# A change to a kernel

A Trainium2 kernel in Tile for eight cores. Each change is traced through the code before it is run; then its result is given, and at the end why.

## The inputs

From the reference program:

~~~python
kernel_name = 'mk_conv_attn_hybrid_d2_conv_nchw128_04632b'
def setup_float32(seed: int = 0):
    np.random.seed(seed)
    _w = jnp.asarray
    def _rec_inputs():
        import jax
        import jax.numpy as jnp
        _gk = jax.random.key(0)
        x = -0.0005207 + 1.001 * jax.random.normal(jax.random.fold_in(_gk, 1), (4, 128, 64, 64), jnp.float32)
        return x
    x = _rec_inputs()
    def _L0_conv_setup():
        import jax, jax.numpy as jnp
        import numpy as np
        B, C, H, W = (4, 128, 64, 64)
        MEDIA_C = 64
        key = jax.random.key(0)
        ks = jax.random.split(key, 5)
        return {'x': jax.random.normal(ks[0], (B, C, H, W), dtype=jnp.float32), 'wq': jax.random.normal(ks[1], (MEDIA_C, C), dtype=jnp.float32) * (1.0 / np.sqrt(C)), 'wk': jax.random.normal(ks[2], (MEDIA_C, C), dtype=jnp.float32) * (1.0 / np.sqrt(C)), 'wv': jax.random.normal(ks[3], (MEDIA_C, C), dtype=jnp.float32) * (1.0 / np.sqrt(C)), 'wo': jax.random.normal(ks[4], (C, MEDIA_C), dtype=jnp.float32) * (1.0 / np.sqrt(MEDIA_C))}
    _L0_conv_all = _L0_conv_setup()
    _L0_conv_in = {k: v for k, v in _L0_conv_all.items() if k in ('wq', 'wk', 'wv', 'wo', )}
    del _L0_conv_all
    def _L1_attn_setup():
        import jax, jax.numpy as jnp
        import numpy as np
        B, T, C = (4, 4096, 128)
        key = jax.random.key(0)
        k1, k2, k3, k4 = jax.random.split(key, 4)
        x = jax.random.normal(k1, (B, T, C), dtype=jnp.float32)
        Wq = jax.random.normal(k2, (C, C), dtype=jnp.float32) * C ** (-0.5)
        Wk = jax.random.normal(k3, (C, C), dtype=jnp.float32) * C ** (-0.5)
        Wv = jax.random.normal(k4, (C, C), dtype=jnp.float32) * C ** (-0.5)
        return {'x': x, 'Wq': Wq, 'Wk': Wk, 'Wv': Wv}
    _L1_attn_all = _L1_attn_setup()
    _L1_attn_in = {k: v for k, v in _L1_attn_all.items() if k in ('Wq', 'Wk', 'Wv', )}
    del _L1_attn_all
    def _L1_ffn_setup():
        import jax, jax.numpy as jnp
        import numpy as np
        BN_EPS = 1e-05
        key = jax.random.key(0)
        k1, k2, k3 = jax.random.split(key, 3)
        B, T, I, H = (64, 2048, 128, 128)
        x = jax.random.normal(k1, (B, T, I), dtype=jnp.float32)
        W = jax.random.normal(k2, (H, I), dtype=jnp.float32) * (1.0 / np.sqrt(I))
        V = jnp.linalg.qr(jax.random.normal(k3, (H, H), dtype=jnp.float32))[0]
        gamma = jnp.ones((H,), dtype=jnp.float32)
        beta = jnp.zeros((H,), dtype=jnp.float32)
        return {'x': x, 'W': W, 'V': V, 'gamma': gamma, 'beta': beta}
    _L1_ffn_all = _L1_ffn_setup()
    _L1_ffn_in = {k: v for k, v in _L1_ffn_all.items() if k in ('W', 'V', 'gamma', 'beta', )}
    del _L1_ffn_all
    return {
        "x": x,
        "L0_conv_wq": _L0_conv_in["wq"],
        "L0_conv_wk": _L0_conv_in["wk"],
        "L0_conv_wv": _L0_conv_in["wv"],
        "L0_conv_wo": _L0_conv_in["wo"],
        "L1_attn_Wq": _L1_attn_in["Wq"],
        "L1_attn_Wk": _L1_attn_in["Wk"],
        "L1_attn_Wv": _L1_attn_in["Wv"],
        "L1_ffn_W": _L1_ffn_in["W"],
        "L1_ffn_V": _L1_ffn_in["V"],
        "L1_ffn_gamma": _L1_ffn_in["gamma"],
        "L1_ffn_beta": _L1_ffn_in["beta"],
    }
def setup_inputs():
    return {k: jnp.asarray(v).astype(jnp.bfloat16) for k, v in setup_float32(0).items()}
~~~

## The kernel

This version passes the check below. Lines that stand in the diff are not repeated here, as marked.

~~~python
# ... lines 1 to 3 stand in the diff
from concourse.libnrt import (
    PhysicalAddress,
    get_dma_mask_from_physical,
    logical_to_physical_core_id,
)
from concourse.masks import make_identity
BF = mybir.dt.bfloat16
F32 = mybir.dt.float32
ACT = mybir.ActivationFunctionType
ALU = mybir.AluOpType
AX = mybir.AxisListType
ET = mybir.EngineType
# ... lines 16 to 23 stand in the diff
    base = arm.logical - arm.logical % 8
    phys = logical_to_physical_core_id(base + rank, arm.node_id_4, trn_type="TRN2")
    pa = PhysicalAddress.from_phys(phys, arm.pa.node_id)
    mask = get_dma_mask_from_physical(arm.pa.phys, phys)
    return pa.pnc, pa.rid, mask
def kernel(tc: tile.TileContext, ins: dict, outs: list) -> None:
    nc = tc.nc
    x = ins["x"]
    out = outs[0]
    V, S, T, P, Y = nc.vector, nc.scalar, nc.tensor, nc.gpsimd, nc.sync
    groups = [list(range(8))]
# ... lines 35 to 40 stand in the diff
        const = es.enter_context(tc.tile_pool(name="const", bufs=1))
        big = es.enter_context(tc.tile_pool(name="big", bufs=1))
        work = es.enter_context(tc.tile_pool(name="work", bufs=2))
        ppool = es.enter_context(tc.tile_pool(name="pp", bufs=4))
# ... lines 45 to 51 stand in the diff
        xa = big.tile([128, 4096], BF, name="xa")
        xr = x[:, :, :, :].rearrange("b c (s p hh) w -> b p c s (hh w)", p=2, hh=2)
        xf = x[:, :, :, :].rearrange("b c h w -> b c (h w)")
        def load_own(q):
            Y.dma_start(
                out=xo[:, 4 * q : 4 * q + 4, :],
                in_=xr[bass.ds(bat, 1), bass.ds(par, 1), :, 4 * q : 4 * q + 4, :],
            )
        def load_all(a, b):
            Y.dma_start(out=xa[:, a:b], in_=xf[bass.ds(bat, 1), :, a:b])
# ... lines 62 to 68 stand in the diff
            load_own(q)
        Wq = const.tile([128, 128], BF, name="Wq")
        Wk = const.tile([128, 128], BF, name="Wk")
        Wv = const.tile([128, 128], BF, name="Wv")
        Wf = const.tile([128, 128], BF, name="Wf")
        Vf = const.tile([128, 128], BF, name="Vf")
        gam = const.tile([128, 1], BF, name="gam")
        bet = const.tile([128, 1], BF, name="bet")
        ident = const.tile([128, 128], BF, name="ident")
        identf = const.tile([128, 128], F32, name="identf")
        make_identity(nc, ident[:])
        make_identity(nc, identf[:])
# ... lines 81 to 89 stand in the diff
        P.dma_start(out=Wf[:], in_=ins["L1_ffn_W"][:, :])
# ... lines 91 to 113 stand in the diff
        G2 = big.tile([128, 2048], BF, name="G2")
        t1 = big.tile([128, 16, 128], F32, name="t1")
        own = [big.tile([128, PAY], BF, name=f"own{q}") for q in range(4)]
# ... lines 117 to 153 stand in the diff
                    jb = 8 * g + k
# ... lines 155 to 166 stand in the diff
                tr_w(WkT[:], Wk[:], 128, 128)
                ps = psM.tile([128, 128], F32, name="m")
                T.matmul(ps[:], lhsT=WqT[:], rhs=WkT[:], start=True, stop=True)
# ... lines 170 to 364 stand in the diff
                                   op0=ALU.add, op1=ALU.subtract)
# ... lines 366 to 419 stand in the diff
~~~

## The check

Each version is built for the chip and then run in the instruction-level simulator with its race detector on. The run must end, and the outputs must be finite and agree with the reference within bounds. A version can fail by a data race, a semaphore race, a deadlock, NaN or inf, wrong values, a read of memory that it has not written, or a refusal by the build. The simulator fills memory that was never written with NaN and refuses most reads of bytes that still belong to an earlier tile. Tile gives a tile its slot at its first write; tiles of one tag take their slots in the order in which the code first writes them, while other ready work may be reordered; a deadlock over slots is found when the kernel is built.

## Change 1, to the kernel above

~~~diff
--- before.py
+++ after.py
@@ -1,3 +1,4 @@
+import numpy as np
 import concourse.bass as bass
 import concourse.tile as tile
 from concourse import mybir
@@ -16,8 +17,8 @@
 WARM = 12
 CH = 4
 SHIFT0 = 16.0
-NEG = -1.0e30
 PAY = 512 + 4 * 129
+LAG = 2
 def input_shard_spec():
     return {}
 def _target(arm, rank):
@@ -35,6 +36,10 @@
     pid = Y.partition_id()
     par = Y.snap(pid % 2)
     bat = Y.snap(pid // 2)
+    vpid = V.partition_id()
+    vpar = V.snap(vpid % 2)
+    vnot = V.snap((vpid + 1) % 2)
+    vhalf = V.snap((vpid % 2) * 2)
     from contextlib import ExitStack
     es = ExitStack()
     with es:
@@ -45,7 +50,7 @@
         wk = const.tile([64, 128], BF, name="wk")
         wq = const.tile([64, 128], BF, name="wq")
         wv = const.tile([64, 128], BF, name="wv")
-        wo = const.tile([128, 64], BF, name="wo")
+        wo = const.tile([128, 128], BF, name="wo")
         S.dma_start(out=wk[:], in_=ins["L0_conv_wk"][:, :])
         S.dma_start(out=wq[:], in_=ins["L0_conv_wq"][:, :])
         xo = big.tile([128, 16, 128], BF, name="xo")
@@ -62,7 +67,8 @@
         load_own(0)
         load_all(0, 1024)
         S.dma_start(out=wv[:], in_=ins["L0_conv_wv"][:, :])
-        S.dma_start(out=wo[:], in_=ins["L0_conv_wo"][:, :])
+        S.dma_start(out=wo[:, 0:64], in_=ins["L0_conv_wo"][:, :])
+        V.memset(wo[:, 64:128], 0.0)
         load_all(1024, 2560)
         load_all(2560, 4096)
         for q in range(1, 4):
@@ -81,9 +87,8 @@
         parf = const.tile([128, 1], F32, name="parf")
         pidx = const.tile([128, 1], mybir.dt.int32, name="pidx")
         mown = const.tile([128, 128], BF, name="mown")
-        moth = const.tile([128, 128], BF, name="moth")
         mhalf = const.tile([128, 4], F32, name="mhalf")
-        ones8 = const.tile([8, 1], F32, name="ones8")
+        sel = const.tile([16, 2], F32, name="sel")
         P.dma_start(out=Wq[:], in_=ins["L1_attn_Wq"][:, :])
         P.dma_start(out=Wk[:], in_=ins["L1_attn_Wk"][:, :])
         P.dma_start(out=Wv[:], in_=ins["L1_attn_Wv"][:, :])
@@ -91,23 +96,19 @@
         P.dma_start(out=Vf[:], in_=ins["L1_ffn_V"][:, :])
         P.dma_start(out=gam[:], in_=ins["L1_ffn_gamma"][:].rearrange("(p o) -> p o", o=1))
         P.dma_start(out=bet[:], in_=ins["L1_ffn_beta"][:].rearrange("(p o) -> p o", o=1))
-        P.memset(mown[:], 0.0)
+        P.memset(mown[:], 1.0)
         P.affine_select(
-            out=mown[:], in_=mown[:], compare_op=ALU.is_ge, fill=NEG, base=0,
+            out=mown[:], in_=mown[:], compare_op=ALU.is_ge, fill=0.0, base=0,
             pattern=[[1, 128]], channel_multiplier=-1,
         )
         V.memset(mhalf[:], -0.5)
-        V.memset(ones8[:], 1.0 / 8.0)
-        import numpy as np
+        tabs = nc.inline_tensor(np.tile(np.eye(2, dtype=np.float32) / 8.0, (8, 1)), name="seltab")
+        Y.dma_start(out=sel[:], in_=tabs[:, :])
         tab = nc.inline_tensor(
             np.repeat(np.array([[0.0], [1.0]], dtype=np.float32), 128, axis=0).reshape(2, 128, 1),
             name="partab",
         )
         Y.dma_start(out=parf[:], in_=tab[bass.ds(par, 1), :, :])
-        moth_f = const.tile([128, 1], F32, name="moth_f")
-        V.tensor_scalar(out=moth_f[:], in0=parf[:], scalar1=-NEG, scalar2=NEG, op0=ALU.mult, op1=ALU.add)
-        V.memset(moth[:], 1.0)
-        V.tensor_scalar(out=moth[:], in0=moth[:], scalar1=moth_f[:], scalar2=None, op0=ALU.mult)
         v1 = big.tile([128, 32, 65], BF, name="v1")
         V.memset(v1[:, :, 64:65], 1.0)
         G = big.tile([128, 2048], BF, name="G")
@@ -117,37 +118,39 @@
         oth = [big.tile([128, PAY], BF, name=f"oth{q}") for q in range(4)]
         for q in range(4):
             P.memset(own[q][:, 512:].rearrange("p (b d) -> p b d", d=129)[:, :, 128:129], 1.0)
-        t2T = big.tile([128, 16, 128], BF, name="t2T")
-        wx = big.tile([128, 16, WARM + 128], BF, name="wx")
-        ys = big.tile([128, 16, 128], BF, name="ys")
-        st6 = big.tile([128, 4, 6], F32, name="st6")
-        rows = big.tile([8, 256], F32, name="rows")
-        halo_o = big.tile([128, 16, WARM], BF, name="halo_o")
-        halo_i = big.tile([128, 17, WARM], BF, name="halo_i")
+        agp = [big.tile([128, 4, 128], BF, name=f"agp{q}") for q in range(2)]
+        for q in range(2):
+            P.memset(agp[q][:, :, 64:128], 0.0)
+        sto = big.tile([128, 4, 2, 2, 256], BF, name="sto")
+        stx = big.tile([128, 2, 2, 2, 256], BF, name="stx")
+        wxn = big.tile([128, WARM + 2048], BF, name="wxn")
+        t2n = big.tile([128, 2048], BF, name="t2n")
+        ys = big.tile([128, 2048], BF, name="ys")
+        st6 = big.tile([128, 8, 6], F32, name="st6")
+        rows = big.tile([16, 128], F32, name="rows")
         Dall = big.tile([128, 32], F32, name="Dall")
-        gath = big.tile([128, 8, 2048], BF, name="gath")
-        outc = big.tile([128, 2048], BF, name="outc")
-        V.memset(halo_i[:], 0.0)
+        gat = [big.tile([128, 8, 512], BF, name=f"gat{g}") for g in range(4)]
+        outc = [big.tile([128, 512], BF, name=f"outc{g}") for g in range(4)]
+        coll = es.enter_context(
+            tc.collective(
+                replica_groups=groups,
+                shared_outs=[o[:] for o in oth] + [rows[:], stx[:]] + [g[:] for g in gat],
+                sems=10,
+            )
+        )
         with (
             tc.psum_pool(name="psS", bufs=2) as psS,
             tc.psum_pool(name="psA", bufs=1) as psA,
             tc.psum_pool(name="psM", bufs=2) as psM,
         ):
-            at_ps = psM.tile([128, 128], F32, name="m")
-            T.matmul(at_ps[:], lhsT=wk[:], rhs=wq[:], start=True, stop=True)
-            AT = const.tile([128, 128], BF, name="AT")
-            V.tensor_copy(out=AT[:], in_=at_ps[:])
             def g_chunk(q):
                 ps = psM.tile([128, 512], F32, name="m")
                 T.matmul(ps[:], lhsT=AT[:], rhs=xo[:, 4 * q : 4 * q + 4, :], start=True, stop=True)
                 V.tensor_copy(out=G[:, 512 * q : 512 * q + 512], in_=ps[:])
-            g_chunk(0)
             def tr_w(dst, src, rows, cols):
                 ps = psM.tile([128, 128], F32, name="m")
                 T.matmul(ps[:cols, :rows], lhsT=src, rhs=ident[:rows, :rows], start=True, stop=True)
                 V.tensor_copy(out=dst, in_=ps[:cols, :rows])
-            wvT = const.tile([128, 64], BF, name="wvT")
-            tr_w(wvT[:], wv[:], 64, 128)
             def v_group(g):
                 ps = psM.tile([128, 8, 64], F32, name="m")
                 for k in range(8):
@@ -155,12 +158,14 @@
                     T.matmul(ps[:, k, :], lhsT=xa[:, jb * 128 : jb * 128 + 128], rhs=wvT[:],
                              start=(k == 0), stop=True, skip_group_check=True)
                 V.tensor_copy(out=v1[:, 8 * g : 8 * g + 8, 0:64], in_=ps[:])
-            woT = const.tile([64, 128], BF, name="woT")
+            AT = const.tile([128, 128], BF, name="AT")
+            wvT = const.tile([128, 64], BF, name="wvT")
+            woT = const.tile([128, 128], BF, name="woT")
             A2T = const.tile([128, 128], BF, name="A2T")
             WfT = const.tile([128, 128], BF, name="WfT")
             VfT = const.tile([128, 128], BF, name="VfT")
             def late_weights():
-                tr_w(woT[:], wo[:], 128, 64)
+                tr_w(woT[:], wo[:], 128, 128)
                 WqT = work.tile([128, 128], BF, name="WqT")
                 WkT = work.tile([128, 128], BF, name="WkT")
                 tr_w(WqT[:], Wq[:], 128, 128)
@@ -170,195 +175,241 @@
                 V.tensor_copy(out=A2T[:], in_=ps[:])
                 tr_w(WfT[:], Wf[:], 128, 128)
                 tr_w(VfT[:], Vf[:], 128, 128)
-            def transp4(src, dst, ps_name="m", rows=128):
-                ps = psM.tile([128, 512], F32, name=ps_name)
-                for k in range(4):
-                    T.matmul(ps[:rows, 128 * k : 128 * k + 128], lhsT=src[:, k, :], rhs=ident[:],
+            def transp(src, dst, nb):
+                ps = psM.tile([128, 512], F32, name="m")
+                for k in range(nb):
+                    T.matmul(ps[:, 128 * k : 128 * k + 128], lhsT=src[:, k, :], rhs=ident[:],
                              start=(k == 0), stop=True, skip_group_check=True)
-                V.tensor_copy(out=dst, in_=ps[:rows, :])
-            def layernorm(src, dst):
+                V.tensor_copy(out=dst, in_=ps[:, : 128 * nb])
+            def layernorm(src, dst, nb):
                 s6 = work.tile([128, 4, 6], F32, name="s6")
                 mv = work.tile([128, 4, 2], F32, name="mv")
-                for k in range(4):
+                for k in range(nb):
                     V.bn_stats(out=s6[:, k, :], in_=src[:, k, :])
-                for k in range(4):
+                for k in range(nb):
                     V.bn_aggr(out=mv[:, k, :], in_=s6[:, k, :])
                 ve = work.tile([128, 4], F32, name="ve")
-                V.tensor_scalar(out=ve[:], in0=mv[:, :, 1], scalar1=1e-5, scalar2=None, op0=ALU.add)
+                V.tensor_scalar(out=ve[:, 0:nb], in0=mv[:, 0:nb, 1], scalar1=1e-5, scalar2=None, op0=ALU.add)
                 rs = work.tile([128, 4], F32, name="rs")
-                P.tensor_tensor(out=rs[:], in0=ve[:], in1=mhalf[:], op=ALU.pow)
-                for k in range(4):
+                P.tensor_tensor(out=rs[:, 0:nb], in0=ve[:, 0:nb], in1=mhalf[:, 0:nb], op=ALU.pow)
+                for k in range(nb):
                     V.tensor_scalar(out=dst[:, k, :], in0=src[:, k, :], scalar1=mv[:, k, 0:1],
                                     scalar2=rs[:, k : k + 1], op0=ALU.subtract, op1=ALU.mult)
             accs = {}
+            now = [0.0]
+            queue = []
+            def later(delay, fn):
+                queue.append((now[0] + delay, fn))
+            def run_due(flush=False):
+                while queue and (flush or queue[0][0] <= now[0]):
+                    queue.pop(0)[1]()
+            def send_own(q):
+                for arm in tc.SwitchCoreId([ET.Pool], n=256):
+                    rank = arm.logical % 8
+                    pnc, rid, mask = _target(arm, rank ^ 1)
+                    coll.remote_dma(oth[q][:], own[q][:], remote_sem=coll.sems[q], pid=pnc,
+                                    routing_id=rid, dma_engine_mask=mask)
+            def wait_own(q):
+                coll.wait_inc(coll.sems[q], 16, acquire=[oth[q][:]])
             def l0_end(q):
                 acc = accs.pop(q)
                 D = Dall[:, 4 * q : 4 * q + 4]
                 V.tensor_copy(out=D, in_=acc[:, :, 64])
                 r = work.tile([128, 4], F32, name="r")
                 V.reciprocal(out=r[:], in_=D)
-                ag = work.tile([128, 4, 64], BF, name="ag")
-                V.tensor_tensor(out=ag[:], in0=acc[:, :, 0:64],
+                ag = agp[q % 2]
+                V.tensor_tensor(out=ag[:, :, 0:64], in0=acc[:, :, 0:64],
                                 in1=r[:].unsqueeze(2).broadcast_to([128, 4, 64]), op=ALU.mult)
-                agT = work.tile([64, 512], BF, name="agT")
-                transp4(ag, agT[:], rows=64)
-                ps = psM.tile([128, 4, 128], F32, name="m")
-                for k in range(4):
-                    T.matmul(ps[:, k, :], lhsT=agT[:, 128 * k : 128 * k + 128], rhs=woT[:],
-                             start=(k == 0), stop=False, skip_group_check=True)
-                    T.matmul(ps[:, k, :], lhsT=xo[:, 4 * q + k, :], rhs=ident[:],
-                             start=False, stop=True, skip_group_check=True)
-                tt = t1[:, 4 * q : 4 * q + 4, :]
-                V.tensor_copy(out=tt, in_=ps[:])
+                agT = work.tile([128, 512], BF, name="agT")
                 n = work.tile([128, 4, 128], BF, name="n")
-                layernorm(tt, n)
-                transp4(n, own[q][:, 0:512])
-                pv = psM.tile([128, 4, 128], F32, name="m")
-                for k in range(4):
-                    T.matmul(pv[:, k, :], lhsT=own[q][:, 128 * k : 128 * k + 128], rhs=Wv[:],
-                             start=(k == 0), stop=True, skip_group_check=True)
-                V.tensor_copy(out=own[q][:, 512:].rearrange("p (b d) -> p b d", d=129)[:, :, 0:128], in_=pv[:])
-                pg = psM.tile([128, 512], F32, name="m")
-                T.matmul(pg[:], lhsT=A2T[:], rhs=own[q][:, 0:512], start=True, stop=True)
-                V.tensor_copy(out=G2[:, 512 * q : 512 * q + 512], in_=pg[:])
-            pend = []
-            def l0_av(q, t, pt):
-                if t == 0:
-                    accs[q] = psA.tile([128, 4, 65], F32, name=f"acc{q % 2}")
-                acc = accs[q]
-                for jj in range(2):
+                def st1():
+                    transp(ag, agT[:], 4)
+                def st2():
+                    ps = psM.tile([128, 4, 128], F32, name="m")
                     for k in range(4):
-                        T.matmul(acc[:, k, :], lhsT=pt[:, jj, 128 * k : 128 * k + 128],
-                                 rhs=v1[:, 2 * t + jj, :],
-                                 start=(t == 0 and jj == 0 and k == 0), stop=(t == 15 and jj == 1),
-                                 skip_group_check=True)
-                if t == 15:
-                    l0_end(q)
+                        T.matmul(ps[:, k, :], lhsT=agT[:, 128 * k : 128 * k + 128], rhs=woT[:],
+                                 start=(k == 0), stop=False, skip_group_check=True)
+                        T.matmul(ps[:, k, :], lhsT=xo[:, 4 * q + k, :], rhs=ident[:],
+                                 start=False, stop=True, skip_group_check=True)
+                    tt = t1[:, 4 * q : 4 * q + 4, :]
+                    V.tensor_copy(out=tt, in_=ps[:])
+                    layernorm(tt, n, 4)
+                def st3():
+                    transp(n, own[q][:, 0:512], 4)
+                def st4():
+                    pv = psM.tile([128, 4, 128], F32, name="m")
+                    for k in range(4):
+                        T.matmul(pv[:, k, :], lhsT=own[q][:, 128 * k : 128 * k + 128], rhs=Wv[:],
+                                 start=(k == 0), stop=True, skip_group_check=True)
+                    V.tensor_copy(out=own[q][:, 512:].rearrange("p (b d) -> p b d", d=129)[:, :, 0:128],
+                                  in_=pv[:])
                     send_own(q)
-            coll = es.enter_context(
-                tc.collective(replica_groups=groups, shared_outs=[o[:] for o in oth] + [rows[:], halo_i[:], gath[:]], sems=7)
-            )
-            def send_own(q):
-                for arm in tc.SwitchCoreId([ET.Pool], n=256):
-                    rank = arm.logical % 8
-                    pnc, rid, mask = _target(arm, rank ^ 1)
-                    coll.remote_dma(oth[q][:], own[q][:], remote_sem=coll.sems[q], pid=pnc,
-                                    routing_id=rid, dma_engine_mask=mask)
-                coll.wait_inc(coll.sems[q], 16, acquire=[oth[q][:]])
-            for q in range(4):
-                for t in range(16):
-                    ps = psS.tile([128, 2, 512], F32, name="s")
+                def st5():
+                    pg = psM.tile([128, 512], F32, name="m")
+                    T.matmul(pg[:], lhsT=A2T[:], rhs=own[q][:, 0:512], start=True, stop=True)
+                    V.tensor_copy(out=G2[:, 512 * q : 512 * q + 512], in_=pg[:])
+                later(1.0, st1)
+                later(2.2, st2)
+                later(6.6, st3)
+                later(7.8, st4)
+                later(8.4, st5)
+            SC = 128.0 ** -0.5
+            def l1_end(q, h):
+                A = accs[q][h]
+                D = Dall[:, 16 + 4 * q + 2 * h : 16 + 4 * q + 2 * h + 2]
+                r = work.tile([128, 2], F32, name="r2")
+                V.reciprocal(out=r[:], in_=A[:, :, 128])
+                t2 = work.tile([128, 2, 128], F32, name="t2")
+                for k in range(2):
+                    V.scalar_tensor_tensor(out=t2[:, k, :], in0=A[:, k, 0:128],
+                                           scalar=r[:, k : k + 1], in1=t1[:, 4 * q + 2 * h + k, :],
+                                           op0=ALU.mult, op1=ALU.add)
+                V.tensor_copy(out=D, in_=A[:, :, 128])
+                n = work.tile([128, 2, 128], BF, name="n2")
+                layernorm(t2, n, 2)
+                t2b = work.tile([128, 2, 128], BF, name="t2b")
+                P.tensor_copy(out=t2b[:], in_=t2[:])
+                nT = work.tile([128, 256], BF, name="nT")
+                def st1():
+                    transp(n, nT[:], 2)
+                def st2():
+                    pw = psM.tile([128, 256], F32, name="m")
+                    T.matmul(pw[:], lhsT=WfT[:], rhs=nT[:], start=True, stop=True)
+                    V.bn_stats(out=st6[:, 2 * q + h, :], in_=pw[:])
+                    V.tensor_copy(out=sto[:, q, h, 0, :], in_=pw[:])
+                def st3():
+                    transp(t2b, sto[:, q, h, 1, :], 2)
+                later(3.2, st1)
+                later(4.2, st2)
+                later(4.8, st3)
+            def l0_steps():
+                for q in range(4):
+                    for t in range(16):
+                        yield ("0", q, t)
+            def l1_steps():
+                for q in range(4):
+                    for kq in range(q + 1):
+                        for kb in range(4):
+                            yield ("1", q, kq, kb)
+            def emit_s(st):
+                ps = psS.tile([128, 2, 512], F32, name="s")
+                pt = ppool.tile([128, 2, 512], BF, name="pt")
+                if st[0] == "0":
+                    _, q, t = st
                     for jj in range(2):
                         jb = 2 * t + jj
                         T.matmul(ps[:, jj, :], lhsT=xa[:, jb * 128 : jb * 128 + 128],
                                  rhs=G[:, 512 * q : 512 * q + 512], start=True, stop=True)
-                    pt = ppool.tile([128, 2, 512], BF, name="pt")
                     S.activation(out=pt[:], in_=ps[:], func=ACT.Exp, bias=-SHIFT0, scale=1.0)
+                    now[0] += 0.91
                     if q == 0 and t % 4 == 0:
                         v_group(t // 4)
-                    if q == 0 and t == 12:
+                    if q == 0 and t == 10:
                         late_weights()
                     if t == 8 and q < 3:
                         g_chunk(q + 1)
-                    pend.append((q, t, pt))
-                    if len(pend) > 2:
-                        l0_av(*pend.pop(0))
-            for a in pend:
-                l0_av(*a)
-            pend.clear()
-            SC = 128.0 ** -0.5
-            def l1_end(q):
-                A = accs.pop(q)
-                D = Dall[:, 16 + 4 * q : 16 + 4 * q + 4]
-                for h in range(2):
-                    V.tensor_copy(out=D[:, 2 * h : 2 * h + 2], in_=A[h][:, :, 128])
-                r = work.tile([128, 4], F32, name="r")
-                V.reciprocal(out=r[:], in_=D)
-                t2 = work.tile([128, 4, 128], F32, name="t2")
-                for k in range(4):
-                    V.scalar_tensor_tensor(out=t2[:, k, :], in0=A[k // 2][:, k % 2, 0:128],
-                                           scalar=r[:, k : k + 1], in1=t1[:, 4 * q + k, :],
-                                           op0=ALU.mult, op1=ALU.add)
-                t2b = work.tile([128, 4, 128], BF, name="t2b")
-                P.tensor_copy(out=t2b[:], in_=t2[:])
-                n = work.tile([128, 4, 128], BF, name="n")
-                layernorm(t2, n)
-                nT = work.tile([128, 512], BF, name="nT")
-                transp4(n, nT[:])
-                pw = psM.tile([128, 4, 128], F32, name="m")
-                T.matmul(pw[:], lhsT=WfT[:], rhs=nT[:], start=True, stop=True)
-                V.bn_stats(out=st6[:, q, :], in_=pw[:].rearrange("p a b -> p (a b)"))
-                V.tensor_copy(out=wx[:, 4 * q : 4 * q + 4, WARM:], in_=pw[:])
-                P.tensor_copy(out=halo_o[:, 4 * q : 4 * q + 4, :], in_=wx[:, 4 * q : 4 * q + 4, 128:])
-                transp4(t2b, t2T[:, 4 * q : 4 * q + 4, :])
-            def l1_av(q, src, sb, d, pt, first, last):
-                if first:
-                    accs[q] = [psA.tile([128, 2, 129], F32, name=f"acc{h}") for h in range(2)]
-                A = accs[q]
-                for jj, (kt, kb) in enumerate(sb):
-                    for k in range(d, 4):
-                        T.matmul(A[k // 2][:, k % 2, :], lhsT=pt[:, jj, 128 * k : 128 * k + 128],
-                                 rhs=kt[:, 512 + 129 * kb : 512 + 129 * kb + 129],
-                                 start=(first and jj == 0 and k % 2 == 0), stop=last,
-                                 skip_group_check=True)
-                if last:
-                    l1_end(q)
-            for q in range(4):
-                steps = []
-                for kq in range(q + 1):
-                    for kb in range(4):
-                        d = kb if kq == q else 0
-                        steps.append((kq, kb, d, kq == q))
-                for si, (kq, kb, d, diag) in enumerate(steps):
-                    ps = psS.tile([128, 2, 512], F32, name="s")
-                    sb = []
+                else:
+                    _, q, kq, kb = st
+                    diag = kq == q
+                    d = kb if diag else 0
                     for jj, kt in enumerate((own[kq], oth[kq])):
                         T.matmul(ps[:, jj, 128 * d :], lhsT=kt[:, 128 * kb : 128 * kb + 128],
                                  rhs=G2[:, 512 * q + 128 * d : 512 * q + 512], start=True, stop=True)
-                        if diag:
-                            T.matmul(ps[:, jj, 128 * d : 128 * d + 128], lhsT=ident[:],
-                                     rhs=(mown if jj == 0 else moth)[:], start=False, stop=True,
-                                     skip_group_check=True)
-                        sb.append((kt, kb))
-                    pt = ppool.tile([128, 2, 512], BF, name="pt")
                     S.activation(out=pt[:, :, 128 * d :], in_=ps[:, :, 128 * d :], func=ACT.Exp,
                                  bias=0.0, scale=SC)
-                    pend.append((q, None, sb, d, pt, si == 0, si == len(steps) - 1))
-                    if len(pend) > 2:
-                        l1_av(*pend.pop(0))
-            for a in pend:
-                l1_av(*a)
-            pend.clear()
+                    if diag:
+                        blk = pt[:, 0, 128 * d : 128 * d + 128]
+                        V.tensor_tensor(out=blk, in0=blk, in1=mown[:], op=ALU.mult)
+                        blk = pt[:, 1, 128 * d : 128 * d + 128]
+                        V.tensor_scalar(out=blk, in0=blk, scalar1=parf[:], scalar2=None, op0=ALU.mult)
+                    now[0] += 1.08 * (4 - d) / 4
+                return pt
+            def emit_av(st, pt):
+                if st[0] == "0":
+                    _, q, t = st
+                    if t == 0:
+                        accs[q] = psA.tile([128, 4, 65], F32, name=f"acc{q % 2}")
+                    acc = accs[q]
+                    for jj in range(2):
+                        for k in range(4):
+                            T.matmul(acc[:, k, :], lhsT=pt[:, jj, 128 * k : 128 * k + 128],
+                                     rhs=v1[:, 2 * t + jj, :],
+                                     start=(t == 0 and jj == 0 and k == 0), stop=(t == 15 and jj == 1),
+                                     skip_group_check=True)
+                    if t == 15:
+                        l0_end(q)
+                else:
+                    _, q, kq, kb = st
+                    diag = kq == q
+                    d = kb if diag else 0
+                    first = kq == 0 and kb == 0
+                    if first:
+                        accs[q] = [psA.tile([128, 2, 129], F32, name=f"acc{h}") for h in range(2)]
+                    A = accs[q]
+                    for h in range(2):
+                        for jj, kt in enumerate((own[kq], oth[kq])):
+                            for k in range(max(d, 2 * h), 2 * h + 2):
+                                T.matmul(A[h][:, k % 2, :], lhsT=pt[:, jj, 128 * k : 128 * k + 128],
+                                         rhs=kt[:, 512 + 129 * kb : 512 + 129 * kb + 129],
+                                         start=(first and jj == 0 and k % 2 == 0),
+                                         stop=(diag and kb == 2 * h + 1 and jj == 1),
+                                         skip_group_check=True)
+                        if diag and kb == 2 * h + 1:
+                            l1_end(q, h)
+            def exchange_a():
+                for arm in tc.SwitchCoreId([ET.Pool], n=256):
+                    rank = arm.logical % 8
+                    pnc, rid, mask = _target(arm, rank ^ 1)
+                    pairs = [(0, 2)] if rank % 2 == 0 else [(0, 0), (1, 1)]
+                    for dst, src in pairs:
+                        coll.remote_dma(stx[:, dst], sto[:, src], remote_sem=coll.sems[5], pid=pnc,
+                                        routing_id=rid, dma_engine_mask=mask)
+            seq = list(l0_steps()) + list(l1_steps())
+            pend = []
+            with tc.manual_schedule(engines={ET.PE, ET.Activation}):
+                at_ps = psM.tile([128, 128], F32, name="m")
+                T.matmul(at_ps[:], lhsT=wk[:], rhs=wq[:], start=True, stop=True)
+                V.tensor_copy(out=AT[:], in_=at_ps[:])
+                g_chunk(0)
+                tr_w(wvT[:], wv[:], 64, 128)
+                for st in seq:
+                    if st[0] == "1" and st[2] == 0 and st[3] == 0:
+                        wait_own(st[1])
+                    if st == ("1", 3, 1, 0):
+                        exchange_a()
+                    pt = emit_s(st)
+                    pend.append((st, pt))
+                    if len(pend) > LAG:
+                        emit_av(*pend.pop(0))
+                    run_due()
+                for a in pend:
+                    emit_av(*a)
+                pend.clear()
+                run_due(flush=True)
             S.preload_act_table(ACT.Sigmoid)
-            mv = work.tile([128, 2], F32, name="bmv")
-            V.bn_aggr(out=mv[:], in_=st6[:].rearrange("p a b -> p (a b)"))
             stt = work.tile([128, 2], F32, name="stt")
-            V.tensor_copy(out=stt[:, 0:1], in_=mv[:, 0:1])
-            V.scalar_tensor_tensor(out=stt[:, 1:2], in0=mv[:, 0:1], scalar=mv[:, 0:1], in1=mv[:, 1:2],
+            V.bn_aggr(out=stt[:], in_=st6[:].rearrange("p a b -> p (a b)"))
+            V.scalar_tensor_tensor(out=stt[:, 1:2], in0=stt[:, 0:1], scalar=stt[:, 0:1], in1=stt[:, 1:2],
                                    op0=ALU.mult, op1=ALU.add)
-            row_ps = psM.tile([1, 2, 128], F32, name="m")
-            for k in range(2):
-                T.matmul(row_ps[:, k, :], lhsT=stt[:, k : k + 1], rhs=identf[:], start=(k == 0), stop=True,
-                         skip_group_check=True)
-            row = work.tile([1, 256], F32, name="row")
-            V.tensor_copy(out=row[:], in_=row_ps[:].rearrange("p a b -> p (a b)"))
+            row_ps = psM.tile([2, 128], F32, name="m")
+            T.matmul(row_ps[:], lhsT=stt[:], rhs=identf[:], start=True, stop=True)
+            row = work.tile([2, 128], F32, name="row")
+            V.tensor_copy(out=row[:], in_=row_ps[:])
             coll.remote_dma_broadcast_einops(rows[:], row[:], remote_sem=coll.sems[4],
                                              repeat="R p c -> S (R p) c")
+            coll.wait_inc(coll.sems[4], 16, acquire=[rows[:]])
             for arm in tc.SwitchCoreId([ET.Pool], n=256):
                 rank = arm.logical % 8
-                pnc, rid, mask = _target(arm, rank ^ 1)
-                o = rank % 2
-                coll.remote_dma(halo_i[:, o : o + 16, :], halo_o[:], remote_sem=coll.sems[5], pid=pnc,
-                                routing_id=rid, dma_engine_mask=mask)
-            coll.wait_inc(coll.sems[4], 16, acquire=[rows[:]])
-            coll.wait_inc(coll.sems[5], 16, acquire=[halo_i[:]])
+                if rank % 2 == 0:
+                    pnc, rid, mask = _target(arm, rank ^ 1)
+                    coll.remote_dma(stx[:, 1], sto[:, 3], remote_sem=coll.sems[5], pid=pnc,
+                                    routing_id=rid, dma_engine_mask=mask)
+                coll.wait_inc(coll.sems[5], 32, acquire=[stx[:]])
             st_ps = psM.tile([128, 2], F32, name="m")
-            for k in range(2):
-                T.matmul(st_ps[:, k : k + 1], lhsT=rows[:, 128 * k : 128 * k + 128], rhs=ones8[:],
-                         start=(k == 0), stop=True, skip_group_check=True)
+            T.matmul(st_ps[:], lhsT=rows[:], rhs=sel[:], start=True, stop=True)
             statv = work.tile([128, 2], F32, name="statv")
+            nm2 = work.tile([128, 1], F32, name="nm2")
             V.tensor_copy(out=statv[:], in_=st_ps[:])
-            nm2 = work.tile([128, 1], F32, name="nm2")
             V.tensor_tensor(out=nm2[:], in0=statv[:, 0:1], in1=statv[:, 0:1], op=ALU.mult)
             ve = work.tile([128, 1], F32, name="bve")
             V.scalar_tensor_tensor(out=ve[:], in0=statv[:, 1:2], scalar=1e-5, in1=nm2[:],
@@ -366,54 +417,74 @@
             bs = work.tile([128, 2], F32, name="bs")
             P.tensor_tensor(out=bs[:, 0:1], in0=ve[:], in1=mhalf[:, 0:1], op=ALU.pow)
             V.tensor_tensor(out=bs[:, 0:1], in0=bs[:, 0:1], in1=gam[:], op=ALU.mult)
-            V.tensor_tensor(out=nm2[:], in0=statv[:, 0:1], in1=bs[:, 0:1], op=ALU.mult)
-            V.tensor_tensor(out=bs[:, 1:2], in0=bet[:], in1=nm2[:], op=ALU.subtract)
-            V.tensor_scalar(out=wx[:, :, WARM:], in0=wx[:, :, WARM:], scalar1=bs[:, 0:1],
-                            scalar2=bs[:, 1:2], op0=ALU.mult, op1=ALU.add)
-            V.tensor_scalar(out=wx[:, :, 0:WARM], in0=halo_i[:, 0:16, :], scalar1=bs[:, 0:1],
-                            scalar2=bs[:, 1:2], op0=ALU.mult, op1=ALU.add)
+            V.scalar_tensor_tensor(out=bs[:, 1:2], in0=statv[:, 0:1], scalar=bs[:, 0:1], in1=bet[:],
+                                   op0=ALU.mult, op1=ALU.subtract)
             big0 = work.tile([128, 1], F32, name="big0")
             V.tensor_scalar(out=big0[:], in0=parf[:], scalar1=30000.0, scalar2=-30000.0,
                             op0=ALU.mult, op1=ALU.add)
-            V.tensor_scalar(out=wx[:, 0, 0:WARM], in0=wx[:, 0, 0:WARM], scalar1=parf[:],
+            def place(g, w, dst):
+                dv = dst.rearrange("p (s two t) -> p two s t", two=2, t=128)
+                ov = sto[:].rearrange("p q h w (s t) -> p q h w s t", t=128)
+                xv = stx[:].rearrange("p q h w (s t) -> p q h w s t", t=128)
+                return (
+                    (dv[:, bass.ds(vpar, 1)], ov[:, bass.ds(vhalf + g // 2, 1), g % 2, w]),
+                    (dv[:, bass.ds(vnot, 1)], xv[:, g // 2 : g // 2 + 1, g % 2, w]),
+                )
+            def norm(dst, src):
+                V.tensor_scalar(out=dst, in0=src, scalar1=bs[:, 0:1], scalar2=bs[:, 1:2],
+                                op0=ALU.mult, op1=ALU.subtract)
+            norm(wxn[:, 0:WARM], sto[:, 1, 1, 0, 256 - WARM :])
+            V.tensor_scalar(out=wxn[:, 0:WARM], in0=wxn[:, 0:WARM], scalar1=parf[:],
                             scalar2=big0[:], op0=ALU.mult, op1=ALU.add)
-        NC = 128 // CH
+            for g in range(4):
+                for dst, src in place(g, 0, wxn[:, WARM + 512 * g : WARM + 512 * g + 512]):
+                    norm(dst, src)
+            for g in range(4):
+                for dst, src in place(g, 1, t2n[:, 512 * g : 512 * g + 512]):
+                    V.tensor_copy(out=dst, in_=src)
+        NL = 512 // CH
         NG = 4
         with (
             tc.psum_pool(name="psR", bufs=2) as psR,
             tc.tile_pool(name="yp", bufs=3) as yp,
         ):
             def lanes(tl, g, off):
-                return tl[:, 4 * g : 4 * g + 4, off : off + (NC - 1) * CH + 1 : CH]
+                a = 512 * g + off
+                return tl[:, a : a + (NL - 1) * CH + 1 : CH]
             prev = [None] * NG
             for k in range(WARM + CH):
                 for g in range(NG):
                     if k < WARM:
-                        yt = yp.tile([128, 4, NC], BF, name=f"y{g}")
+                        yt = yp.tile([128, NL], BF, name=f"y{g}")
                         dst = yt[:]
                     else:
                         dst = lanes(ys, g, k - WARM)
                     if k == 0:
-                        S.activation(out=dst, in_=lanes(wx, g, 0), func=ACT.Sigmoid)
+                        S.activation(out=dst, in_=lanes(wxn, g, 0), func=ACT.Sigmoid)
                     else:
-                        ps = psR.tile([128, 4, NC], F32, name=f"r{g}")
-                        T.matmul(ps[:], lhsT=ident[:], rhs=lanes(wx, g, k), start=True, stop=False)
+                        ps = psR.tile([128, NL], F32, name=f"r{g}")
+                        T.matmul(ps[:], lhsT=ident[:], rhs=lanes(wxn, g, k), start=True, stop=False)
                         T.matmul(ps[:], lhsT=VfT[:], rhs=prev[g], start=False, stop=True)
                         S.activation(out=dst, in_=ps[:], func=ACT.Sigmoid)
                     prev[g] = dst
             for g in range(NG):
-                V.tensor_tensor(out=outc[:, 512 * g : 512 * g + 512],
-                                in0=ys[:, 4 * g : 4 * g + 4, :].rearrange("p a b -> p (a b)"),
-                                in1=t2T[:, 4 * g : 4 * g + 4, :].rearrange("p a b -> p (a b)"), op=ALU.add)
+                V.tensor_tensor(out=outc[g][:], in0=ys[:, 512 * g : 512 * g + 512],
+                                in1=t2n[:, 512 * g : 512 * g + 512], op=ALU.add)
         for arm in tc.SwitchCoreId([ET.Pool], n=256):
             rank = arm.logical % 8
-            pnc, rid, mask = _target(arm, 0)
-            coll.remote_dma(gath[:, rank, :], outc[:], remote_sem=coll.sems[6], pid=pnc,
-                            routing_id=rid, dma_engine_mask=mask)
-            if rank == 0:
-                coll.wait_inc(coll.sems[6], 96, acquire=[gath[:]])
-        orr = out[:, :, :, :].rearrange("b c (s p hh) w -> b c p s (hh w)", p=2, hh=2)
+            for g in range(4):
+                if rank != 0:
+                    pnc, rid, mask = _target(arm, 0)
+                    coll.remote_dma(gat[g][:, rank, :], outc[g][:], remote_sem=coll.sems[6 + g], pid=pnc,
+                                    routing_id=rid, dma_engine_mask=mask)
+                else:
+                    coll.wait_inc(coll.sems[6 + g], 80, acquire=[gat[g][:]])
+        orr = out[:, :, :, :].rearrange("b c h w -> b c (h w)").rearrange("b c (f n) -> c b f n", f=2)
         with tc.If(pid == 0):
-            for r in range(8):
-                Y.dma_start(out=orr[r // 2, :, r % 2, :, :],
-                            in_=gath[:, r, :].rearrange("p (s t) -> p s t", t=128))
+            for g in range(4):
+                c0, c1 = 512 * g, 512 * g + 512
+                Y.dma_start(out=orr[:, 0, 0, c0:c1], in_=outc[g][:])
+            for g in range(4):
+                c0, c1 = 512 * g, 512 * g + 512
+                Y.dma_start(out=orr[:, :, 1, c0:c1], in_=gat[g][:, 1:8:2, :])
+                Y.dma_start(out=orr[:, 1:4, 0, c0:c1], in_=gat[g][:, 2:8:2, :])
~~~

### Trace

1. Hunks in diff order.
   - Header: `NEG` goes, `LAG = 2` and numpy come in. `vpar`, `vnot` and `vhalf` are Vector registers.
   - `wo` becomes 128 wide, its right half set to zero.
   - Masks: `mown` is now 1/0 and `moth` goes. `sel` [16,2] replaces `ones8`.
   - Buffers: `agp`, `sto` [128,4,2,2,256], `stx` [128,2,2,2,256], `wxn`, `t2n`, `gat[4]`, `outc[4]`. The collective moves up, with `sems=10`.
   - Main loop: PE and Activation are scheduled manually. Stages are deferred through `later`/`run_due`, and `wait_own` is split from `send_own`.
   - `exchange_a` is new: early sends of `sto` on `sems[5]`.
   - Statistics go through [2,128] rows; a second exchange follows; `place` and `norm` use dynamic indices.
   - The recurrence uses contiguous halves. The gather uses `sems[6..9]`, and the output DMAs change.

2. Masking. Is a zero multiply after Exp equal to the additive mask? `blk = pt[:, 0, 128*d : 128*d+128]` is multiplied by `mown` (keep where column ≥ row). The other core's block is multiplied by `parf`: 1 on odd cores, 0 on even. The denominators come from the ones column of `own`/`oth`, so zeroed weights drop out there too. The inputs are layernormed and `SC` is 128^-0.5, the same size as off-diagonal scores, so overflow has no printed source. Closed by the two `blk` lines.

3. PSUM. `psS` has 2 slots of 4096 B, 4 banks. `psA` has acc0 and acc1, 2 banks. `psM` has 2 slots, 2 banks. The total is 8, as the Trainium skill's PSUM page allows. L1 accumulators are 2·129·4 = 1032 B, inside one bank. Each h uses `start` once, at kq=0, kb=0, jj=0, k even; k odd lands on cleared bits in disjoint columns, which that page says overwrites. `psR` has 4 tags × 2 = 8 banks, after the earlier pools close. No fault.

4. Width changes. `tr_w(woT[:], wo[:], 128, 128)` gives [128,128] with rows 64..127 zero; `agT` rows 64..127 are zero through `P.memset(agp[q][:, :, 64:128], 0.0)`. The contraction over 128 is therefore finite. `place`: `dv` is [128,2,2,128] from 512 = 2·2·128, and each side of a pair is [128,1,2,128]. Shapes agree.

5. Semaphore counts. The old gather waited for 96 with rank 0 sending to itself; now rank 0 does not send and the wait is 80, a drop of 16. That fits a self-send of 16, and the pair sends also count 16. For `sems[5]`, an odd rank sends two DMAs (32) to its even peer. An even rank sends one early and one late, 32 to its odd peer. Each receiver waits for the full 32, so no intermediate count is trusted. The highest index is 9, within `sems=10`.

6. L0 deferral. Each L0 q advances `now` by 16·0.91 = 14.56, more than the longest delay of 8.4, so q=0..2 finish their stages within the next q. Measure time from the end of L0 emission. Step i pops step i−2, so `("0",3,15)` is popped when L1 step (0,0,1) has been emitted: `now` = 1.08 + 0.81 = 1.89. Its st4 is due at 9.69 and st5 at 10.29. L1 q=0 adds 2.70, q=1 adds 4.32 + 2.70, ending at 9.72. So st4 (with `send_own(3)`) runs there and st5 runs at 10.80. L1 q=3 starts at 21.06, and `wait_own(3)` is there. Both precede their readers. Closed by these sums.

7. Is `sto[:, 2]` written when `exchange_a` sends it? The even arm uses `pairs = [(0, 2)]`, so it reads all of `sto[:, 2]`: both h and both w. The trigger is `if st == ("1", 3, 1, 0): exchange_a()`, before that step's `emit_s`.
   - q=2: 8 full steps take 9.72 to 18.36. The diagonal steps then give 19.44, 20.25, 20.79, 21.06.
   - q=3, kq=0: 22.14, 23.22, 24.30, 25.38. `exchange_a` is therefore traced at `now` = 25.38, after the `run_due` at 25.38.
   - `l1_end(2,0)` comes from `emit_av` of (2,2,1), popped once (2,2,3) is emitted, at 21.06. Its st1 is due at 24.26, st2 at 25.26, st3 at 25.86.
   - `l1_end(2,1)` comes from (2,2,3), popped once (3,0,1) is emitted, at 23.22. Its st1 is due at 26.42, st2 at 27.42, st3 at 28.02.

   The queue is first-in first-out and, before the final flush, `run_due` pops its head only once it is due, so nothing here runs earlier than its due time. At 25.38 only `sto[:,2,0,0,:]` can have been written. `sto[:,2,0,1,:]` and both parts of `sto[:,2,1]` are written by code traced later.

8. Can anything else fill those bytes first or order the send after the writes? `sto` has no memset in the printed code; its writers are st2's `V.tensor_copy(out=sto[:, q, h, 0, :], ...)` and st3's `transp`. The send is traced before the writes, so the dependency becomes write-after-read: the writes wait for the send. `sto` is the only tile of its tag in the `bufs=1` pool `big`, so no earlier-tile refusal is involved. The even core ships bytes that still hold the NaN fill.

9. Does that data matter? On odd ranks `place` reads `xv[:, g // 2 : g // 2 + 1, g % 2, w]`: for g=1, w=0 it reads `stx[:,0,1,0]`, the received unwritten part. `norm` puts it in `wxn`, and the matmuls and Sigmoid carry it into `ys`. For w=1, `t2n` takes `stx[:,0,0,1]` and `stx[:,0,1,1]`, added straight into `outc`. No later send overwrites `stx[:,0]` on the odd core; the second even send goes to `stx[:,1]`.

10. Odd arm: it sends `sto[:,0]` and `sto[:,1]`. `l1_end(1,1)` is popped at 9.72 + 2.16 = 11.88, so its st3 is due at 16.68, well before 25.38. This arm is sound. The late send of `sto[:,3]` follows `run_due(flush=True)`, also sound.

11. Statistics and output. `rows` [16,128] times `sel` (eye/8 repeated) sums eight cores per statistic. `bs[:,1]` is mean·scale − bet and `norm` subtracts it, so signs agree. The output writes half f = rank % 2, with odd ranks `1:8:2` and even ranks `2:8:2`, and rank 0 from `outc`. No fault.

12. Weighing. The one fault is step 7: the early exchange precedes the deferred writes of `sto[:,2]`, fixed by program order and thus certain on even ranks. Its root is a read of unwritten bytes; since such memory is filled with NaN and a plain copy moves it on, the forecast is NaN showing on the way, with an unwritten-read report as the near alternative.

Verdict before the run: it produces NaN or inf (chance of passing: 4 in 100).

### Result

The version read memory that it had not written, or went out of bounds.

~~~text
concourse.bass_interp.WorkerFailure: Worker process crashed during simulation: 1 (exit code 1), 5 (exit code 1)
Worker 1 raised RuntimeError: Attempt to read data for sbuf tensor sto_183 (id: 39) accessed memory that's partially uninitialized
(The other workers' errors are in this exception's `raised`, and on stderr.)
~~~

## Trying a fix

Step 7 found this: the message's unwritten `sto_183` is the `sto[:, 2]` that even ranks send. The tensor named is `sto`, which the sending core reads, so the report likely comes from the senders' side. The call needs every `sto[:, 2]` writer traced before it; step `("1", 3, 2, 0)` supplies that.

~~~diff
--- before.py
+++ after.py
@@ -376,5 +376,5 @@
                     if st[0] == "1" and st[2] == 0 and st[3] == 0:
                         wait_own(st[1])
-                    if st == ("1", 3, 1, 0):
+                    if st == ("1", 3, 2, 0):
                         exchange_a()
                     pt = emit_s(st)
~~~

At the new place `now` is 25.38 + 4.32 = 29.70, past 28.02, the due time of the last writer of `sto[:, 2]`, and nothing due later stands ahead of it in the queue. The sends stay inside the attention loop, and `sems[5]` still gains 32. No space changes. The risk is a second fault behind this one, in the odd cores' dynamic reads or the later exchange, which the stopped run never showed. Chance of passing: 77 in 100.

The patched version passed the check.

The pass fits the order counted from the code: with the trigger at `("1", 3, 2, 0)`, the sends are traced at 29.70, after the last writer of `sto[:, 2]` has run at 28.62. It does not show whether the named workers are receivers, and nothing was run on a chip. The patch cures the fault. It gives up four steps of the send's early start, for both arms, although the odd arm's data was ready.

## Why change 1 failed

The rule that decides is one of order: a read takes a buffer's bytes as the writes traced before it leave them, and a writer traced later waits for that read. Together with the check's rule on unwritten bytes it makes the early send a refusal.

Before the change no queue deferred the stages. `halo_o` was filled within `l1_end`, and its send was traced after the last `l1_av` call, so every writer came first.

A chip would be harmed (not run): odd cores would take stale bytes into `stx[:, 0]`, which no later send overwrites, and use them in `wxn` and `t2n`.

The trace in hindsight. The cause was right, the forecast outcome was not: the run stopped at the read of unwritten `sto`, before any NaN could travel. Step 7 decided it, and its times recount.

Step 8 is false in "The even core ships bytes that still hold the NaN fill": the simulator refused the read. The path of step 9 into `wxn` and `outc` was therefore not reached in the run. Step 12 is false in "NaN showing on the way": it rested on a guess that a copy would move the fill on, and it set the true outcome aside as "the near alternative".

The pass of the patched version settles the semaphore counts of step 5 for the simulator. The trace named no second fault, and the pass showed none.

To carry over. When stages that write a buffer are deferred by a modelled time, compare the due time of the last write, and of every stage ahead of it in the queue, with the time at which a fixed loop step sends that buffer. Where the check refuses reads of unwritten bytes, forecast the refusal at the send rather than NaN downstream.
